# A change to a kernel

A Trainium2 kernel in raw Bass. Each change is traced through the code before it is run; then its result is given, and at the end why.

## The inputs

The reference program's inputs, by name, type and shape:

~~~text
L0_attn_x: float32 [4, 512, 128]
L0_attn_W_dq: float32 [64, 128]
L0_attn_W_uq: float32 [128, 64]
L0_attn_W_dkv: float32 [64, 128]
L0_attn_W_uk: float32 [128, 64]
L0_attn_W_uv: float32 [128, 64]
L0_attn_W_o: float32 [128, 128]
L0_ffn_router_w: float32 [128, 8]
L0_ffn_w0_kernel: float32 [8, 128, 688]
L0_ffn_w1_kernel: float32 [8, 128, 688]
L0_ffn_wo_kernel: float32 [8, 688, 128]
L1_attn_Wq: float32 [128, 128]
L1_attn_Wk: float32 [128, 128]
L1_attn_Wv: float32 [128, 128]
L1_attn_Wo: float32 [128, 128]
L1_attn_bo: float32 [128]
L1_ffn_Wr1: float32 [128, 32]
L1_ffn_br1: float32 [32]
L1_ffn_Wr2: float32 [32, 8]
L1_ffn_br2: float32 [8]
L1_ffn_Ws1: float32 [128, 512]
L1_ffn_bs1: float32 [512]
L1_ffn_Ws2: float32 [512, 128]
L1_ffn_bs2: float32 [128]
L1_ffn_We1: float32 [8, 128, 512]
L1_ffn_be1: float32 [8, 512]
L1_ffn_We2: float32 [8, 512, 128]
L1_ffn_be2: float32 [8, 128]
~~~

## The kernel

This version passes the check below. Parts that the changes do not touch are left out, as marked.

~~~python
from contextlib import ExitStack
import concourse.bass as bass
from concourse import mybir
F32 = mybir.dt.float32
F32R = mybir.dt.float32r
BF16 = mybir.dt.bfloat16
ALU = mybir.AluOpType
ACT = mybir.ActivationFunctionType
AX = mybir.AxisListType.X
P = 128
BATCH, SEQ, C = 4, 512, 128
TOK = BATCH * SEQ
TILES = TOK // P
# ... lines 14 to 16 left out
G, E = 8, 8
GTOK = TOK // G
CAP = (int(2.0 * GTOK / E) + 3) // 4 * 4
HID0 = 688
HCH = -(-HID0 // P)
HP = 8 * -(-HID0 // (8 * HCH))
HSZ = [min(HP, HID0 - HP * c) for c in range(HCH)]
SLOTS = E * CAP
SPLITS0 = HCH // 2
SPLIT_AT = {HCH - SPLITS0 + k: slice(2 * HP * k, min(2 * HP * (k + 1), HID0)) for k in range(SPLITS0)}
OUT0 = [2, 3, 4, 7]
DOWN0 = [4, 7]
TURN = [2, 4]
RING0 = 4
EP = SLOTS // P
HID1 = 512
ICH = HID1 // P
# ... lines 34 to 40 stand in the diff
HD = C // NH
KVL = 64
QUADS = NH // 4
UNITS = BATCH * QUADS
SCALE = float(HD) ** -0.5
NEG = -1e30
MROW = 3 * HD
MAXIMA = [(r, blocks) for r in range(4) for blocks in ((QT - 2, 0), (QT - 1,), (1,))]
NMAX = len(MAXIMA)
MAX_FIRST = [0, 2, 3, 5, 6, 8, 9, 10]
MAX_SECOND = {0: 1, 2: 4, 4: 7, 7: 11}
WEIGH = [(kt, q, q + (SEQ - P * kt) // 2) for kt in range(QT) for q in (P * kt, P * kt + (SEQ - P * kt) // 2)][:5]
WEIGH_LAST = [(QT - 2, SEQ - P, SEQ), (QT - 1, SEQ - P, SEQ)]
VW = 32
F1_LOADS = 6
EARLY = 4 * SLOTS // HID1
SPLIT_ORDER = [("up", e) for e in range(EARLY)] + [("router", 0)] + [("up", e) for e in range(EARLY, E1)] + \
# ... lines 58 to 66 left out
def constants():
# ... lines 68 to 83 left out
    part("q_lo")[:, 0] = np.where(lane // HD == 1, -1.0, 0.0)
    part("k_lo")[:, 0] = np.where(lane // HD == 2, -1.0, np.where((lane == MROW) | (lane == MROW + 1), 1.0, 0.0))
    part("k_one")[:, 0] = np.where((lane == MROW) | (lane == MROW + 1), 1.0, 0.0)
    return t
class Chain:
    def __init__(self, eng, sem):
        self.eng, self.sem, self.n, self.i, self.per = eng, sem, 0, None, 0
    def step(self, ins):
        self.need(self.mark(ins))
    def mark(self, ins):
        ins.then_inc(self.sem, 1)
        self.n += 1
        return self.n
    def need(self, n):
        self.eng.wait_ge(self.sem, n if self.i is None else self.i * self.per + n)
    def loop(self, i, per):
        self.i, self.per, self.start = i, per, self.n
# ... lines 101 to 104 left out
def program(nc, a, const, out):
    ctx = ExitStack()
    with ctx:
# ... lines 108 to 118 left out
        def const_part(name, rows=P):
            lo, hi = CONST_AT[name]
            return K[0:rows, lo:hi]
        IDENT, IOTA = const_part("ident"), const_part("iota")
# ... lines 123 to 131 left out
        X = sb("X", [P, TILES, C])
# ... lines 133 to 146 left out
        lg, ex, raw, eq, key, m1, rest, m2, place = [te("r_" + n) for n in
                                                   "lg ex raw eq key m1 rest m2 place".split()]
# ... lines 149 to 197 left out
        part, total = eo_f[:, TOK:TOK + 512], eo_f[:, TOK + 512:TOK + 1024]
        wT = eo_f[0:VW, TOK + 1024:TOK + 1024 + TOK // 2].bitcast(BF16)
        awk, at = {}, 0
        for n, rows, cols in (("dq", KVL, C), ("uq", C, KVL), ("dkv", KVL, C), ("uk", C, KVL), ("uv", C, KVL),
                              ("o", C, C), ("q1", C, C), ("k1", C, C), ("v1", C, C), ("o1", C, C),
                              ("uqT", KVL, C), ("woT0", C, C), ("mqT", C, C), ("keffT", KVL, C), ("veff", KVL, C), ("be1_rows", E1 * ICH, P), ("be2_rows", E1, C)):
            awk[n] = eo_f[0:rows, at:at + cols]
# ... lines 205 to 207 left out
        wq_rep = sb("wq_rep", [P, NH, 4, HD])
        wk_rep = sb("wk_rep", [P, NH, 4, HD])
# ... lines 210 to 222 left out
        prod = wide_part(0, 2 * NH * NH * HD).rearrange("p (s x) -> p s x", s=2)
        pvp = wide_part(4, 2 * NH * HD * NH).rearrange("p (s x) -> p s x", s=2)
# ... lines 225 to 228 left out
        vT_t = eo_f[:, 1024:1024 + 4 * C].rearrange("p (s d h) -> p s d h", s=4, d=HD)
        sc_t = eo_f[:, 1536:1536 + 4 * NH * NH].rearrange("p (s q k) -> p s q k", s=4, q=NH)
        pr_t = eo_f[:, 2560:2560 + 4 * NH * NH].rearrange("p (s q k) -> p s q k", s=4, q=NH)
        hmax, hsum, hrec = [sb(n, [P, 4, NH]) for n in ("hmax", "hsum", "hrec")]
        pvs = sb("pvs", [P, 2, NH, HD])
        heads_d = nc.dram_tensor("heads_d", (BATCH, NH, SEQ, HD), F32).ap()
        orec = sb("orec", [P, 16])
        otmp = sb("otmp", [P, 16, HD])
        prepared = [(uqT, KVL, C), (woT0, C, C), (wq_rep[:, :, 0:3, :], C, C), (mqT, C, C), (keffT, KVL, C), (veff, KVL, C),
                    (wk_rep[:, :, 0:3, :], C, C), (wv[:, :], C, C)] + \
                   [(wqkv[:, C * n:C * n + C], C, C) for n in range(3)] + \
                   [(woT1[:, :], C, C), (be1c[:, :, :].rearrange("p e c -> p (e c)"), P, E1 * ICH), (be2c[:, :], P, E1)]
        repeated = (2, 6)
        pairs = [ctx.enter_context(nc.psum_tensor(f"banks{n}", [P, 2, 512], F32)) for n in range(4)]
        B = [pairs[n // 2][:, n % 2, :] for n in range(8)]
        x_in, ident_in, const_in, aw_in, f0_in, f1_in, consts_up, zeros_up, x_out = [
            sem(n) for n in "x_in ident_in const_in aw_in f0_in f1_in consts_up zeros_up x_out".split()]
        vec_self, act_self, pool_self = sem("vec_self"), sem("act_self"), sem("pool_self")
        prep_ps, prep_sb = sem("prep_ps"), sem("prep_sb")
        ln = sems("ln", "var std xn xt_ps xt xl")
        split_h, split_l, d1_in = sem("split_h"), sem("split_l"), sem("d1_in")
        mx0 = sems("mx0", "w_in0 w_in1 wo_in0 wo_in1 wh wl oh ol m1 p1 m1c p2 gates gt cmb ei el hh rest")
        F0 = ("logits shifted ex disp disp_ps up gelu hid down eo eot_ps eot ct_ps ct out x")
# ... lines 252 to 258 stand in the diff
            s["half"] = half
            s["split"] = {3: 0, 5: 1}.get(half)
            s["pass"] = {0: 0, 2: 1}.get(half)
        def projected(n):
            return 2 + n if isinstance(n, int) and n < 6 else 6
        block = ctx.enter_context(nc.Block())
        def head_products(u, slot, q0, q1):
            n = q1 - q0
            q4 = qk_t[:, slot, 0:C].rearrange("p (q d) -> p q d", q=NH)[:, q0:q1, :].unsqueeze(2).to_broadcast([P, n, NH, HD])
            k4 = qk_t[:, slot, C:2 * C].rearrange("p (k d) -> p k d", k=NH).unsqueeze(1).to_broadcast([P, n, NH, HD])
            return prod[:, slot % 2, :].rearrange("p (q k d) -> p q k d", q=NH, k=NH)[:, q0:q1, :, :], q4, k4
        def expert_weights(n):
            which, e = SPLIT_ORDER[n]
            if which == "router":
                return wr1[:, :], wr1_h[:, :], wr1_l[:, :]
            if which == "up":
# ... lines 275 to 283 left out
        def _(sp):
            sp.dma_start(IDENT, const[:, 0:P]).then_inc(ident_in, 16)
# ... lines 286 to 330 left out
            def mixing(s):
                with sp.Fori(0, BATCH) as i:
                    for n in range(4):
                        sp.wait_ge(s["o"], 4 * i + n + 1)
                        sp.dma_start(heads_d[bass.ds(i, 1), :, P * n:P * n + P, :].rearrange("b h p d -> p (b h) d"),
                                     o_all[:, bass.ds(4 * i + n, 1), :].rearrange("p t (h d) -> p (t h) d", h=NH))\
                          .then_inc(s["o_out"], 16)
                    sp.wait_ge(s["o_out"], 64 * i + 64)
                    rows = heads_d[bass.ds(i, 1), :, :, :].rearrange("b h s d -> (b h s d)")
                    sp.dma_start(o_rows[:, bass.ds(4 * i, 4), :], rows.rearrange("(t p c) -> p t c", p=P, c=C))\
                      .then_inc(s["rows"], 16)
# ... lines 342 to 358 left out
        def _(pool):
# ... lines 360 to 365 left out
            def first_low(s):
                pool.wait_ge(mx0["wh"], SPLITS0 * (E * s["pass"] + 1))
                pool.tensor_tensor(w_l[0][:, :, :], w_f[0], w_h[:, :, :].bitcast(F32), ALU.subtract).then_inc(mx0["wl"], SPLITS0)
            def low_parts(s):
                def pair(i, last=False):
                    for n in range(2):
                        e = E * s["pass"] + 2 * i + n
                        for k, (rows, c) in enumerate(((HP, slice(0, HCH - 1)), (HSZ[-1], slice(HCH - 1, HCH)))):
                            pool.wait_ge(mx0["oh"], 2 * e + k + 1)
                            pool.tensor_tensor(wo_l[n][0:rows, c, :], wo_s[n][0:rows, c, :], wo_h[0:rows, n, c, :].bitcast(F32),
                                               ALU.subtract).then_inc(mx0["ol"], 1)
                        if not (last and n == 1):
                            gate(4 * i + 2 * n + 2, 1 - n)
                            for k, hc in enumerate(SPLIT_AT.values()):
                                pool.wait_ge(mx0["wh"], SPLITS0 * (e + 1) + k + 1)
                                pool.tensor_tensor(w_l[1 - n][:, :, hc], w_f[1 - n][:, :, hc], w_h[:, :, hc].bitcast(F32),
                                                   ALU.subtract).then_inc(mx0["wl"], 1)
                def gate(t, half):
                    rows = wide[:, bass.ds(t, 2), :].rearrange("p t (e c) -> p t e c", e=E)
                    dst = cmb[:, 2 * half:2 * half + 2, :].rearrange("p t (e c) -> p t e c", e=E)
                    pool.tensor_tensor(dst, rows, rest[:, bass.ds(t, 2), :].unsqueeze(3).to_broadcast([P, 2, E, CAP]), ALU.mult)\
# ... lines 387 to 392 left out
                pair(E // 2 - 1, last=True)
            def values(s):
                def fill(b, j):
                    pool.tensor_copy(va[j][:, :, :, 0:HD],
                                     vtok[:, bass.ds(4 * b, 4), 4 * HD * j:4 * HD * (j + 1)]
                                     .rearrange("p t (r d) -> p t r d", r=4)).then_inc(s["va"], 1)
                pool.wait_ge(s["v"], 4)
                for j in range(4):
                    ins = pool.memset(va[j][:, :, :, :], 0.0)
                ch.step(ins)
                for j in range(4):
                    pool.memset(va[j][:, :, :, HD:HD + 1], 1.0)
                for j in range(4):
                    fill(0, j)
                with pool.Fori(0, 3) as i:
                    for j in range(4):
                        pool.wait_ge(s["pv"], 4 * i + j + 1)
                        fill(i + 1, j)
            def mixing(s):
# ... lines 412 to 423 stand in the diff
                        pool.wait_ge(s["pv_free"], u - 1)
                    p4 = pr_t[:, j, :, :].unsqueeze(2).to_broadcast([P, NH, HD, NH])
                    v4 = vT_t[:, j, :, :].unsqueeze(1).to_broadcast([P, NH, HD, NH])
                    pool.tensor_tensor(pvp[:, j % 2, :].rearrange("p (q d k) -> p q d k", q=NH, d=HD), p4, v4, ALU.mult)\
                        .then_inc(s["pv"], 1)
                def step(u, j, first=False, last=False):
                    if not last:
# ... lines 431 to 437 stand in the diff
                    step(u, u)
                with pool.Fori(1, BATCH - 1) as i:
                    for n in range(4):
                        step(4 * i + n, n)
                for n in range(4):
                    step(12 + n, n, last=(n == 3))
                weigh(15, 3)
            def bias_row(s):
                pool.wait_ge(ln["xt"], BLOCKS * s["half"] + 1)
                pool.memset(h1[RH:RH + 1, :], 1.0).then_inc(s["ones_row"], 1)
            def split_weights():
                for n in range(SPLITS):
                    full, hi, lo = expert_weights(n)
                    pool.wait_ge(split_h, n + 1)
                    pool.tensor_tensor(lo, full, hi.bitcast(F32), ALU.subtract).then_inc(split_l, 1)
                pool.wait_ge(split_l, SPLITS)
            def mixture1(s):
                bias_row(s)
                for k in range(BLOCKS * ICH):
                    pool.wait_ge(s["silu"], k + 1)
                    pool.tensor_tensor(hid_l[:, k % RING, :], hid_f[:, k % RING, :],
                                       hid_h[:, k % RING, :].bitcast(F32), ALU.subtract).then_inc(s["rest_s"], 1)
                def add(i, e):
# ... lines 461 to 463 left out
                    if e == E - 1 and not (isinstance(i, int) and i == 0):
                        pool.wait_ge(s["out"], i)
                    pool.tensor_tensor(total if e == E - 1 else part, part, wout[:, e % 2, :], ALU.add).then_inc(s["sum"], 1)
                for e in range(1, E):
                    add(0, e)
                with pool.Fori(1, BLOCKS) as i:
                    for e in range(1, E):
                        add(i, e)
# ... lines 472 to 481 left out
        def _(act):
# ... lines 483 to 493 left out
            def high_weights(first, last):
                for n in range(first, last):
# ... lines 496 to 499 left out
            def take(k):
                dst, rows, cols = prepared[k]
                act.wait_ge(prep_ps, k + 1)
                src = B[k % 2][0:rows, 0:cols]
                if k in repeated:
                    src = src.rearrange("p (h d) -> p h d", h=NH).unsqueeze(2).to_broadcast([P, NH, 3, HD])
                act.activation(dst, src, ACT.Copy).then_inc(prep_sb, 1)
            def mixture0(s, first):
                norm(s)
                act.wait_ge(s["shifted"], 1)
                act.activation(ex[:, :, :], lg[:, :, :], ACT.Exp).then_inc(s["ex"], 1)
                act.activation(unused[:, :], IDENT[0:1, 0:1], ACT.Gelu_apprx_tanh)
# ... lines 512 to 530 left out
                def high(c, i, n, first, last):
                    if c < 2:
                        rows, cc = ((HP, slice(0, HCH - 1)), (HSZ[-1], slice(HCH - 1, HCH)))[c]
                        if c == 0:
                            act.wait_ge(mx0[f"wo_in{n}"], 32 * (i + 1) + 16 * E * s["pass"])
                        act.activation(wo_h[0:rows, n, cc, :], wo_s[n][0:rows, cc, :], ACT.Copy).then_inc(mx0["oh"], 1)
                    elif c == 2 and not (first and n == 0):
                        outputs(i if n else i - 1, 1 - n)
                    elif c in SPLIT_AT and not (last and n == 1):
# ... lines 540 to 543 left out
                def pair(i, first=False, last=False):
                    for n in range(2):
                        for c in range(HCH):
# ... lines 547 to 551 left out
                            high(c, i, n, first, last)
# ... lines 553 to 557 left out
                pair(E // 2 - 1, last=True)
# ... lines 559 to 568 left out
            def mixture1(s):
# ... lines 570 to 575 left out
                act.activation(ex[:, :, :], lg[:, :, :], ACT.Exp).then_inc(s["ex"], 1)
# ... lines 577 to 589 left out
                def expert(i, e):
                    for c in range(ICH):
                        hidden(BLOCKS * ICH + E * ICH * i + ICH * e + c, (ICH * e + c) % RING, e, c, c + 1 < ICH)
                        if c == 1:
                            act.wait_ge(s["wb_ps"], E * i + e + 1)
                            if not (isinstance(i, int) and i == 0 and e < 2):
# ... lines 596 to 608 left out
            def attention(s):
                norm(s)
                def hi(n, k):
                    act.wait_ge(s["a_full"], n + 1)
                    if isinstance(n, int) and 2 <= n < 6:
                        act.wait_ge(s["a_free"], n - 1)
                    act.activation(qk_hi[:, k, :], B[projected(n)], ACT.Identity, bias=(K_ONE if k else 0.0)).then_inc(s["a_hi"], 1)
                def max_hi(n, u, j):
                    act.wait_ge(s["a_full"], n + 1)
                    if not (isinstance(u, int) and u == 0):
                        act.wait_ge(s["nm_dma"], 32 * u)
                    act.activation(nm[:, 0, :], B[6][0:4, :], ACT.Identity, scale=-1.0).then_inc(s["nm_hi"], 1)
                def step(u, j, base, do):
                    n = base
                    for x in range(8):
                        kt, rp = x // 2, x % 2
                        q0 = P * kt
                        act.wait_ge(s["st"], 8 * u + x + 1)
                        act.activation(pt[:, kt, 2 * rp:2 * rp + 2, q0:SEQ], pairs[1 + rp][:, :, q0:SEQ],
                                       ACT.Exp, scale=SCALE).then_inc(s["exp"], 1)
                        if x in (0, 4) and "a" in do:
                            hi(n, x // 4)
                            n += 1
                        if x == 1 and "o" in do:
                            act.wait_ge(s["pv"], u)
                            act.activation(osb, B[7], ACT.Copy).then_inc(s["os"], 1)
                        if x == 2 and "m" in do:
                            max_hi(n, u + 1, (j + 1) % 4)
                            n += 1
# ... lines 638 to 642 left out
                    act.activation(vtok[:, 4 * q:4 * q + 4, :].rearrange("p t c -> p (t c)"), B[2 + q], ACT.Copy)\
                       .then_inc(s["v"], 1)
                step(0, 0, 7, "am")
                with act.Fori(0, 3) as i:
                    for n in range(4):
                        step(4 * i + 1 + n, (1 + n) % 4, 10 + 16 * i + 4 * n, "amo")
                step(13, 1, 58, "mo")
                norm_std(0, TILES - QT)
                step(14, 2, 60, "mo")
                step(15, 3, 62, "o")
                act.wait_ge(s["pv"], UNITS)
                act.activation(osb, B[7], ACT.Copy).then_inc(s["os"], 1)
                norm_std(TILES - QT, TILES)
            def mixing(s):
                norm(s)
                def evacuate(u, j):
# ... lines 659 to 665 stand in the diff
                       .then_inc(s["qkv"], 1)
                def exponentials(u, j):
                    act.wait_ge(s["sub"], u + 1)
                    act.activation(pr_t[:, j, :, :], sc_t[:, j, :, :], ACT.Exp, scale=SCALE).then_inc(s["ex"], 1)
                def turned(b):
                    act.wait_ge(s["ot_ps"], b + 1)
                    act.activation(o_T[:, :], B[6], ACT.Copy).then_inc(s["ot"], 1)
                for u in range(2):
                    evacuate(u, u)
                for u in range(5):
                    evacuate(u + 2, (u + 2) % 4)
                    exponentials(u, u % 4)
# ... lines 678 to 691 stand in the diff
                turned(BATCH - 1)
                norm_std(TILES - 4, TILES)
            norm_std(0, TILES)
            mixture0(PH[0], True)
            attention(PH[1])
            mixture0(PH[2], False)
            mixture1(PH[3])
            mixing(PH[4])
            mixture1(PH[5])
        @block.vector
        def _(dve):
            ch = Chain(dve, vec_self)
            def bc(col, n=E):
                return col.unsqueeze(2).to_broadcast([P, TILES, n])
            def bce(row):
                return row.unsqueeze(1).to_broadcast([P, TILES, E])
            def tables():
                dve.wait_ge(ident_in, 16)
                dve.wait_ge(const_in, 32)
                dve.tensor_copy(ident_b[:, :], IDENT)
# ... lines 712 to 716 left out
            def norm_stats(t0, t1):
# ... lines 718 to 725 left out
                dve.tensor_scalar(std[:, t0:t1], mv[:, t0:t1, 1], EPS, None, ALU.add).then_inc(ln["var"], 1)
            def norm_apply(t0, t1, part):
                dve.wait_ge(ln["std"], part)
                ch.step(dve.reciprocal(rstd[:, t0:t1], std[:, t0:t1]))
                for t in range(t0, t1):
                    dve.tensor_scalar(XN[:, t, :], X[:, t, :], mv[:, t, 0:1], rstd[:, t:t + 1], ALU.subtract, ALU.mult)\
                       .then_inc(ln["xn"], 1)
            def norm(s):
                for q in range(BLOCKS):
                    dve.wait_ge(ln["xt"], BLOCKS * s["half"] + q + 1)
                    cols = slice(512 * q, 512 * q + 512)
                    dve.tensor_tensor(XTL[:, cols], B[q % 2], XTH[:, cols].bitcast(F32), ALU.subtract)\
                       .then_inc(ln["xl"], 1)
            def softmax(s, bank):
                dve.wait_ge(s["logits"], 1)
                lps = bank[:, 0:TILES * E].rearrange("p (t e) -> p t e", e=E)
                ch.step(dve.tensor_reduce(top[:, :], lps, AX, ALU.max))
                dve.tensor_tensor(lg[:, :, :], lps, bc(top[:, :]), ALU.subtract).then_inc(s["shifted"], 1)
                dve.wait_ge(s["ex"], 1)
                ch.step(dve.tensor_reduce(sm[:, :], ex[:, :, :], AX, ALU.add))
                ch.step(dve.reciprocal(rs[:, :], sm[:, :]))
                ch.step(dve.tensor_tensor(raw[:, :, :], ex[:, :, :], bc(rs[:, :]), ALU.mult))
            def first_max(src, gate, one_hot):
                ch.step(dve.tensor_reduce(gate[:, :], src[:, :, :], AX, ALU.max))
                ch.step(dve.tensor_tensor(eq[:, :, :], src[:, :, :], bc(gate[:, :]), ALU.is_equal))
                ch.step(dve.tensor_tensor(key[:, :, :], eq[:, :, :], bce(REV), ALU.mult))
                ch.step(dve.tensor_reduce(km[:, :], key[:, :, :], AX, ALU.max))
                ch.step(dve.tensor_tensor(one_hot[:, :, :], key[:, :, :], bc(km[:, :]), ALU.is_equal))
            def kept(ps, one_hot):
                ch.step(dve.scalar_tensor_tensor(one_hot[:, :, :], ps, float(CAP), one_hot[:, :, :], ALU.is_lt, ALU.mult))
            def place_of(ps, one_hot, at):
                return dve.scalar_tensor_tensor(at[:, :, :], ps, 1.0, one_hot[:, :, :], ALU.add, ALU.mult)
            def mixture0(s, first):
# ... lines 759 to 765 left out
                ch.step(dve.scalar_tensor_tensor(rest[:, :, :], m1[:, :, :], 0.5, raw[:, :, :], ALU.is_lt, ALU.mult))
# ... lines 767 to 775 left out
                ch.step(dve.tensor_tensor(m2[:, :, :], m2[:, :, :], bc(some2[:, :]), ALU.mult))
# ... lines 777 to 780 left out
                dve.tensor_tensor(place[:, :, :], place[:, :, :], key[:, :, :], ALU.add).then_inc(mx0["gates"], 1)
                dve.wait_ge(mx0["gates"], s["pass"] + 1)
                def gate_table():
                    ch.step(dve.tensor_tensor(m1[:, :, :], m1[:, :, :], bc(gate1[:, :]), ALU.mult))
                    ch.step(dve.tensor_tensor(m2[:, :, :], m2[:, :, :], bc(gate2[:, :]), ALU.mult))
                    dve.tensor_tensor(rest[:, :, :], m1[:, :, :], m2[:, :, :], ALU.add).then_inc(mx0["gt"], 1)
                def low_inputs(g):
                    dve.wait_ge(mx0["ei"], G * s["pass"] + g + 1)
                    dve.tensor_tensor(ei_l[:, :, g, :], B[5 + g % 2].rearrange("p (e c) -> p e c", e=E),
                                      ei_h[:, :, g, :].bitcast(F32), ALU.subtract).then_inc(mx0["el"], 1)
                for t in range(TILES):
                    dve.tensor_tensor(wide[:, t, :].rearrange("p (e c) -> p e c", e=E),
                                      IOTA.unsqueeze(1).to_broadcast([P, E, CAP]),
                                      place[:, t, :].unsqueeze(2).to_broadcast([P, E, CAP]), ALU.is_equal).then_inc(s["disp"], 1)
# ... lines 795 to 799 left out
                with dve.Fori(0, E // 2) as i:
                    for n in range(2):
                        for c in range(HCH):
# ... lines 803 to 806 left out
                            dve.tensor_tensor(hid0_f[0:m, ring, :], hid0_f[0:m, ring, :], B[2 + c % 2][0:m, :], ALU.mult)\
                               .then_inc(s["hid"], 1)
                            dve.wait_ge(mx0["hh"], E * HCH * s["pass"] + k + 1)
                            dve.tensor_tensor(hid0_l[0:m, ring, :], hid0_f[0:m, ring, :], hid0_h[0:m, ring, :].bitcast(F32),
                                              ALU.subtract).then_inc(mx0["rest"], 1)
# ... lines 812 to 822 left out
            def add_half(s, q, ps):
                dve.wait_ge(s["out"], q + 1)
                xq = X[:, 4 * q:4 * q + 4, :].rearrange("p t c -> p (t c)")
                ins = dve.scalar_tensor_tensor(xq, ps, 0.5, xq, ALU.mult, ALU.add)
                ins.then_inc(s["x"], 1)
                dve.wait_ge(s["x"], q + 1)
            def mixture1(s):
# ... lines 830 to 832 left out
                ch.step(dve.scalar_tensor_tensor(rest[:, :, :], m1[:, :, :], -2.0, raw[:, :, :], ALU.mult, ALU.add))
                first_max(rest, gate2, m2)
                dve.tensor_tensor(e2t[:, :], gate2[:, :], gate1[:, :], ALU.subtract).then_inc(s["dlt"], 1)
                dve.wait_ge(s["e2"], 1)
                ch.step(dve.tensor_scalar(dent[:, :], e2t[:, :], 1.0, None, ALU.add))
                ch.step(dve.reciprocal(w1t[:, :], dent[:, :]))
                ch.step(dve.tensor_tensor(w2t[:, :], w1t[:, :], e2t[:, :], ALU.mult))
                ch.step(dve.tensor_tensor(m1[:, :, :], m1[:, :, :], bc(w1t[:, :]), ALU.mult))
                ch.step(dve.tensor_tensor(m2[:, :, :], m2[:, :, :], bc(w2t[:, :]), ALU.mult))
                ch.step(dve.tensor_tensor(rest[:, :, :], m1[:, :, :], m2[:, :, :], ALU.add))
                for n in range(WPARTS - 1):
                    ch.step(dve.tensor_copy(m1_b[:, :, :], rest[:, :, :]))
                    ch.step(dve.tensor_copy(wpad[:, :, E * n:E * n + E], m1_b[:, :, :]))
                    ch.step(dve.tensor_tensor(rest[:, :, :], rest[:, :, :], wpad[:, :, E * n:E * n + E], ALU.subtract))
                dve.tensor_copy(wpad[:, :, E * (WPARTS - 1):E * WPARTS], rest[:, :, :]).then_inc(s["wpad"], 1)
                for i in range(BLOCKS):
                    dve.wait_ge(s["down"], i + 1)
                    dve.tensor_scalar(shared[:, 512 * i:512 * i + 512], B[SHARED_BANK[i]], be2c[:, E:E1], None, ALU.add)\
                       .then_inc(s["shared"], 1)
                def low(i, e, c):
# ... lines 853 to 856 left out
                    dve.tensor_tensor(hid_l[:, k, :], hid_f[:, k, :], hid_h[:, k, :].bitcast(F32),
                                      ALU.subtract).then_inc(s["rest"], 1)
# ... lines 859 to 862 left out
                def weigh(i, e):
                    dve.wait_ge(s["down"], BLOCKS + E * i + e + 1)
                    dve.wait_ge(s["wb"], E * i + e + 1)
                    if e > 2 or not (isinstance(i, int) and i == 0) and e < 2:
                        dve.wait_ge(s["sum"], (E - 1) * i + e - 2 + (e < 2))
                    dve.scalar_tensor_tensor(wout[:, e % 2, :], B[6 + e % 2], be2c[:, e:e + 1], wb[:, e % 2, :],
                                             ALU.add, ALU.mult).then_inc(s["wout"], 1)
                    if e == 0:
                        if not (isinstance(i, int) and i == 0):
                            dve.wait_ge(s["sum"], (E - 1) * i)
                        dve.wait_ge(s["wout"], E * i + 1)
                        dve.tensor_tensor(part, wout[:, 0, :], shared[:, bass.ds(512 * i, 512)], ALU.add)
                def add_out(i):
                    dve.wait_ge(s["out"], i + 1)
                    xq = X[:, bass.ds(4 * i, 4), :].rearrange("p t c -> p (t c)")
                    dve.scalar_tensor_tensor(xq, B[5], 0.5, xq, ALU.mult, ALU.add).then_inc(s["x"], 1)
                def block(i, first=False, last=False):
                    for e in range(E):
                        nxt = (i, e + 1) if e + 1 < E else (i + 1, 0)
                        more = e + 1 < E or not last
# ... lines 883 to 891 left out
                        if last and s["half"] + 1 < len(PH):
# ... lines 893 to 904 left out
                block(BLOCKS - 1, last=True)
# ... lines 906 to 910 left out
            def attention(s):
                def split(n, u, j, k):
# ... lines 913 to 915 left out
                    dve.scalar_tensor_tensor(dst[j], qk_hi[:, k, :].bitcast(F32), lo, B[projected(n)], ALU.mult, ALU.add)\
                       .then_inc(s["a_free"], 1)
                def max_lo(n, u, j):
                    dve.wait_ge(s["nm_hi"], u + 1)
                    dve.scalar_tensor_tensor(nm[:, 1, :], B[6][0:4, :], -1.0, nm[:, 0, :].bitcast(F32),
                                             ALU.mult, ALU.subtract).then_inc(s["nm"], 1)
                    dve.wait_ge(s["nm"], u + 1)
                    dve.sem_inc(s["a_free"], 1)
                def maxima(u, j, g):
# ... lines 925 to 927 left out
                    for qt in blocks:
                        ins = dve.tensor_reduce(mx[:, j % 2, qt, r:r + 1], B[g % 2][:, at:at + P * (qt + 1)], AX, ALU.max)
                        at += P * (qt + 1)
                    ins.then_inc(s["mx"], 1)
                def heads_out(n, u):
                    dve.wait_ge(s["a_full"], n + 1)
                    if not (isinstance(u, int) and u == 0):
                        dve.wait_ge(s["heads"], u)
                    o = B[6].rearrange("p (k v) -> p k v", v=VW)
                    ch.step(dve.reciprocal(orec[:, :], o[:, :, HD]))
                    rec = orec[:, :].unsqueeze(2).to_broadcast([P, 16, HD])
                    dve.tensor_tensor(otmp[:, :, :], o[:, :, 0:HD], rec, ALU.mult).then_inc(s["a_free"], 1)
                def heads_add(n, u, b, j):
                    dve.wait_ge(s["a_free"], n + 1)
                    o4 = otmp[:, :, :].rearrange("p (t r) d -> p t (r d)", r=4)
                    cols = slice(4 * HD * j, 4 * HD * (j + 1))
                    xs = X[:, bass.ds(4 * b, 4), cols]
                    dve.tensor_tensor(xs, xs, o4, ALU.add).then_inc(s["heads"], 1)
                def step(u, b, j, base, do):
                    n = base
                    for x in range(8):
                        if "b" in do:
                            maxima(u + 2, (j + 2) % 4, MAX_FIRST[x])
                        if x == 7 and "o" in do:
                            heads_add(n - 1, u - 1, b if j else b - 1, (j + 3) % 4)
                        if x in (1, 5) and "a" in do:
                            split(n, u + 3, (j + 3) % 4, x // 4)
                            n += 1
                        if x == 3 and "m" in do:
                            max_lo(n, u + 1, (j + 1) % 4)
                            n += 1
                        if x == 6 and "o" in do:
                            heads_out(n, u - 1)
                            n += 1
                        if "b" in do and x in MAX_SECOND:
                            maxima(u + 2, (j + 2) % 4, MAX_SECOND[x])
# ... lines 964 to 974 left out
                with dve.Fori(0, 3) as i:
                    ch.loop(i, 4)
# ... lines 977 to 982 left out
                norm_stats(0, done)
                step(14, 3, 2, 60, "mo")
                norm_apply(0, done, parts)
                step(15, 3, 3, 62, "o")
                heads_out(63, UNITS - 1)
                heads_add(63, UNITS - 1, 3, 3)
                dve.wait_ge(s["heads"], UNITS)
                norm_stats(done, TILES)
                norm_apply(done, TILES, parts)
            def mixing(s):
                def outputs(u, j):
                    dve.wait_ge(s["pv"], u + 1)
                    p4 = pvp[:, j % 2, :].rearrange("p (q d k) -> p q d k", q=NH, d=HD)
                    dve.tensor_reduce(pvs[:, j % 2, :, :], p4, AX, ALU.add).then_inc(s["pv_free"], 1)
                def divide(u, j):
                    dve.wait_ge(s["pv_free"], u + 1)
# ... lines 999 to 1038 stand in the diff
                    ch.end(BATCH - 2)
                step(13, 1)
                dve.wait_ge(s["x"], BATCH - 2)
                norm_stats(0, TILES - 8)
                step(14, 2)
                norm_apply(0, TILES - 8, parts)
# ... lines 1045 to 1051 stand in the diff
                add_out(BATCH - 1)
                dve.wait_ge(s["x"], BATCH)
                norm_stats(TILES - 4, TILES)
                norm_apply(TILES - 4, TILES, parts)
            dve.wait_ge(x_in, 64)
            mixture0(PH[0], True)
            attention(PH[1])
            mixture0(PH[2], False)
            mixture1(PH[3])
            mixing(PH[4])
            mixture1(PH[5])
        @block.tensor
        def _(pe):
            pe.wait_ge(ident_in, 16)
            w = awk
            gives = [(0, None, w["uq"]), (0, None, w["o"]),
                     (1, w["dq"], uqT),
# ... lines 1069 to 1075 left out
            def give(k):
                need, lhsT, rhs = gives[k]
                _, rows, cols = prepared[k]
                if need > 0:
                    pe.wait_ge(prep_sb, need)
                o = B[k % 2][0:rows, 0:cols]
                if lhsT is None:
                    ins = pe.transpose(o, rhs, IDENT[0:rhs.shape[0], 0:rhs.shape[0]])
# ... lines 1084 to 1086 left out
            def norm(s):
                for t in range(TILES):
# ... lines 1089 to 1093 left out
                    ins = pe.transpose(B[(t // 4) % 2][:, P * (t % 4):P * (t % 4) + P], XN[:, t, :], IDENT)
# ... lines 1095 to 1102 left out
            def mixture0(s, first):
# ... lines 1104 to 1153 left out
                def pair(i, first=False):
                    for n in range(2):
                        xin = [v[:, bass.ds(2 * i + n, 1), :, :].rearrange("p e g c -> p (e g c)") for v in (ei_h, ei_l)]
                        for c in range(HCH):
# ... lines 1158 to 1169 left out
                            if c in TURN:
                                k = TURN.index(c)
                                pe.wait_ge(mx0["cmb"], G * s["pass"] + 2 * i + n + 1)
                                for ep in range(EP):
                                    ins = pe.transpose(B[5 + k][:, P * ep:P * ep + P],
                                                       cmb[:, 2 * n + k, P * ep:P * ep + P], IDENT)
# ... lines 1176 to 1183 left out
                def slots_turn(g):
                    if g >= 2:
                        pe.wait_ge(s["eot"], g - 1)
                    for ep in range(EP):
                        ins = pe.transpose(B[g % 2][:, P * ep:P * ep + P], eo[:, g, 2 * ep:2 * ep + 2, :].rearrange("p e c -> p (e c)"), IDENT)
# ... lines 1189 to 1202 left out
            def mixture1(s):
# ... lines 1204 to 1217 left out
                def up(k, block, e, c):
                    if not (isinstance(k, int) and k < ICH):
# ... lines 1220 to 1241 left out
                for t in range(TILES):
                    if t % 4 == 0 and t >= 8:
                        pe.wait_ge(s["wt"], t // 4 - 1)
                    ins = pe.transpose(B[(t // 4) % 2][0:VW, P * (t % 4):P * (t % 4) + P], wpad[:, t, :], IDENT)
# ... lines 1246 to 1249 left out
                def up_next(i, e, c):
                    if c == 1 and not (isinstance(i, int) and i == 0 and e == 0):
# ... lines 1252 to 1256 left out
                def turn(i):
                    pe.wait_ge(s["sum"], (E - 1) * (i + 1))
                    if not (isinstance(i, int) and i == 0):
                        pe.wait_ge(s["x"], i)
                    for k in range(4):
                        ins = pe.transpose(B[5][:, P * k:P * k + P], total[:, P * k:P * k + P], IDENT)
                    ins.then_inc(s["out"], 1)
                def block(i, first=False, last=False):
                    for e in range(E):
                        for c in range(ICH):
                            if e + 1 < E:
                                up_next(i, e + 1, c)
                            elif not last:
# ... lines 1270 to 1282 left out
                block(BLOCKS - 1, last=True)
                turn(BLOCKS - 1)
            def attention(s):
# ... lines 1286 to 1288 left out
                def project(n, b, j, k):
                    if not (isinstance(n, int) and n < 6):
                        pe.wait_ge(s["a_free"], n)
                    w = (wq_rep, wk_rep)[k][:, 4 * j:4 * j + 4, :, :].rearrange("p r s d -> p (r s d)")
                    pe.matmul(B[projected(n)], w, XT[:, bass.ds(SEQ * b, SEQ)], start=True, stop=True).then_inc(s["a_full"], 1)
                def max_rows(n, u, j):
                    pe.wait_ge(s["a_free"], n)
                    pe.wait_ge(s["mx"], NMAX * (u + 1) + 1)
                    for qt in range(QT):
                        ins = pe.transpose(B[6][0:4, P * qt:P * qt + P], mx[:, j % 2, qt, :], IDENT)
                    ins.then_inc(s["a_full"], 1)
                def heads_turn(n, u):
                    pe.wait_ge(s["a_free"], n)
                    pe.wait_ge(s["os"], u + 1)
                    for qt in range(QT):
                        ins = pe.transpose(B[6][:, P * qt:P * qt + P], osb[:, P * qt:P * qt + P], IDENT)
# ... lines 1305 to 1324 left out
                def rows(u, j, g):
                    rows_mask(u, g)
                    rows_scores(j, g)
                def scores(u, j, x, beside=None):
                    kt, rp = x // 2, x % 2
                    q0 = P * kt
                    if not (isinstance(u, int) and u == 0 and x < 2):
                        pe.wait_ge(s["exp"], 8 * u + x - 1)
                    for k in range(2):
                        pe.matmul(pairs[1 + rp][:, k, q0:q0 + P], ident_b[:, :], mask_kq_b[:, :],
                                  start=True, stop=False, skip_group_check=True)
                    if beside is not None:
                        rows_scores(*beside)
                    for k in range(2):
                        r = 2 * rp + k
                        h = slice(32 * r, 32 * r + 32)
                        ins = pe.matmul(pairs[1 + rp][:, k, q0:SEQ], ks[j][h, P * kt:P * kt + P], qs[j][h, q0:SEQ],
                                        start=False, stop=True, skip_group_check=True)
                    ins.then_inc(s["st"], 1)
                def weigh(u, j, kt, q0, q1):
                    if kt == 0 and q0 == 0:
                        pe.wait_ge(s["va"], u + 1)
                        if not (isinstance(u, int) and u == 0):
# ... lines 1348 to 1352 left out
                    if kt == QT - 1:
                        ins.then_inc(s["pv"], 1)
                def step(u, b, j, base, do):
                    n = base
                    pe.wait_ge(s["a_free"], base)
                    pe.wait_ge(s["nm_dma"], 32 * (u + 1))
                    for x in range(8):
                        if "b" in do:
                            rows_mask(u + 2, MAX_FIRST[x])
                        scores(u, j, x, ((j + 2) % 4, MAX_FIRST[x]) if "b" in do else None)
                        if x == 0 and "a" in do:
                            project(n, b + 1 if j else b, (j + 3) % 4, 0)
                            n += 1
                        if x == 2 and "m" in do:
                            max_rows(n, u + 1, (j + 1) % 4)
                            n += 1
                        if x == 4 and "a" in do:
                            project(n, b + 1 if j else b, (j + 3) % 4, 1)
                            n += 1
                        if x == 6 and "o" in do:
                            heads_turn(n, u - 1)
                            n += 1
                        if "b" in do and x in MAX_SECOND:
                            rows(u + 2, (j + 2) % 4, MAX_SECOND[x])
                        if x < 2 and "o" in do:
                            weigh(u - 1, (j + 3) % 4, *WEIGH_LAST[x])
                        if x > 2:
                            weigh(u, j, *WEIGH[x - 3])
                for n in range(6):
                    project(n, 0, n // 2, n % 2)
                pe.wait_ge(s["a_free"], 2)
                for g in range(NMAX):
                    rows(0, 0, g)
# ... lines 1386 to 1391 left out
                for g in range(NMAX):
                    rows(1, 1, g)
# ... lines 1394 to 1400 left out
                step(15, 3, 3, 62, "o")
                for x in range(2):
                    weigh(UNITS - 1, 3, *WEIGH_LAST[x])
                heads_turn(63, UNITS - 1)
            def mixing(s):
                norm(s)
                def project(b):
                    pe.wait_ge(s["rows"], 16 * b + 16)
                    for k in range(4):
                        ins = pe.transpose(B[6][:, P * k:P * k + P], o_rows[:, 4 * b + k, :], IDENT)
                    ins.then_inc(s["ot_ps"], 1)
                    pe.wait_ge(s["ot"], b + 1)
                    if b > 0:
                        pe.wait_ge(s["x"], b)
                    for k in range(4):
                        o = B[7][:, P * k:P * k + P]
# ... lines 1417 to 1430 stand in the diff
            attention(PH[1])
            mixture0(PH[2], False)
            mixture1(PH[3])
            mixing(PH[4])
            mixture1(PH[5])
INPUTS = ["L0_attn_x", "L0_attn_W_dq", "L0_attn_W_uq", "L0_attn_W_dkv", "L0_attn_W_uk", "L0_attn_W_uv", "L0_attn_W_o",
          "L0_ffn_router_w", "L0_ffn_w0_kernel", "L0_ffn_w1_kernel", "L0_ffn_wo_kernel",
          "L1_attn_Wq", "L1_attn_Wk", "L1_attn_Wv", "L1_attn_Wo", "L1_attn_bo",
          "L1_ffn_Wr1", "L1_ffn_br1", "L1_ffn_Wr2", "L1_ffn_br2", "L1_ffn_Ws1", "L1_ffn_bs1", "L1_ffn_Ws2", "L1_ffn_bs2",
          "L1_ffn_We1", "L1_ffn_be1", "L1_ffn_We2", "L1_ffn_be2"]
def kernel(**inputs):
    import numpy as np
    import concourse.bacc as bacc
    from concourse.bass_utils import run_bass_kernel_spmd
    nc = bacc.Bacc("TRN2", target_bir_lowering=False, num_devices=1)
    arrays, args = {}, {}
# ... lines 1447 to 1456 left out
~~~

## The check

Each version is built for the chip and then run in the instruction-level simulator with its race detector on. The run must end, and the outputs must be finite and agree with the reference within bounds. A version can fail by a data race, a semaphore race, a deadlock, NaN or inf, wrong values, a read of memory that it has not written, or a refusal by the build. The simulator fills memory that was never written with NaN and refuses most reads of bytes that still belong to an earlier tile.

## Change 1, to the kernel above

~~~diff
--- before.py
+++ after.py
@@ -34,7 +34,7 @@
 E1 = E + 1
 RH = C // 4
 RING = 8
-POOL_HEADS = 5
+POOL_HEADS = 4
 WPARTS = 3
 SHARED_BANK = [6, 7, 5, 4]
 NH = 16
@@ -252,7 +252,7 @@
         F1 = ("ones_row h1_ps h1 logits shifted ex dlt e2 wpad wt_ps wt wb_ps wb up silu hi rest_s rest down shared "
               "wout sum out x")
         AT = ("v_ps v va a_full a_hi a_free mx_ps mx nm_hi nm nm_dma st exp pv os heads")
-        MX = "qkv_ps qkv prod max sub ex pv_free pv o o_out rows ot_ps ot out_ps x"
+        MX = "qkv_ps qkv prod made sc_ps sub ex pv_free pv o o_out rows ot_ps ot out_ps x"
         PH = [sems("f0a", F0), sems("at0", AT), sems("f0b", F0),
               sems("f1a", F1), sems("at1", MX), sems("f1b", F1)]
         for half, s in enumerate(PH):
@@ -412,12 +412,8 @@
                 def products(u, j):
                     pool.wait_ge(s["qkv"], u + 1)
                     if not (isinstance(u, int) and u < 2):
-                        pool.wait_ge(s["max"], u - 1)
+                        pool.wait_ge(s["sc_ps"], u - 1)
                     pool.tensor_tensor(*head_products(u, j, NH - POOL_HEADS, NH), ALU.mult).then_inc(s["prod"], 1)
-                def less_max(u, j):
-                    pool.wait_ge(s["max"], u + 1)
-                    m3 = hmax[:, j, :].unsqueeze(2).to_broadcast([P, NH, NH])
-                    pool.tensor_tensor(sc_t[:, j, :, :], sc_t[:, j, :, :], m3, ALU.subtract).then_inc(s["sub"], 1)
                 def weigh(u, j):
                     pool.wait_ge(s["ex"], u + 1)
                     if not (isinstance(u, int) and u < 2):
@@ -431,7 +427,6 @@
                         products(u + 1, (j + 1) % 4)
                     if not first:
                         weigh(u - 1, (j + 3) % 4)
-                    less_max(u, j)
                 products(0, 0)
                 step(0, 0, first=True)
                 for u in range(1, 4):
@@ -659,7 +654,7 @@
                     act.wait_ge(s["qkv_ps"], u + 1)
                     if not (isinstance(u, int) and u < 4):
                         act.wait_ge(s["pv"], u - 3)
-                        act.wait_ge(s["max"], u - 3)
+                        act.wait_ge(s["sub"], u - 3)
                     act.activation(qk_t[:, j, :], B[2 + j % 2][:, 0:2 * C], ACT.Copy)
                     act.activation(vT_t[:, j, :, :].rearrange("p d h -> p h d"),
                                    B[2 + j % 2][:, 2 * C:3 * C].rearrange("p (h d) -> p h d", h=NH), ACT.Copy)\
@@ -678,14 +673,14 @@
                 with act.Fori(0, BATCH - 2) as i:
                     for n in range(4):
                         evacuate(4 * i + n + 7, (n + 3) % 4)
-                        exponentials(4 * i + n + 5, (n + 1) % 4)
                         if n == 2:
                             turned(i)
+                        exponentials(4 * i + n + 5, (n + 1) % 4)
                 for u in range(13, TILES):
                     if u + 2 < TILES:
                         evacuate(u + 2, (u + 2) % 4)
                     exponentials(u, u % 4)
-                    if u == 14:
+                    if u == 13:
                         norm_std(0, TILES - 8)
                 turned(BATCH - 2)
                 norm_std(TILES - 8, TILES - 4)
@@ -999,40 +994,42 @@
                     r3 = hrec[:, j, :].unsqueeze(2).to_broadcast([P, NH, HD])
                     dve.tensor_tensor(o_all[:, bass.ds(u, 1), :].rearrange("p t (q d) -> p (t q) d", q=NH),
                                       pvs[:, j % 2, :, :], r3, ALU.mult).then_inc(s["o"], 1)
-                def step(u, j, score=True, total=True, out=True):
-                    summed = ch.n
+                def step(u, j, score=True, exps=True, out=True):
+                    last, summed = (j + 3) % 4, ch.n
                     if score:
                         dve.wait_ge(s["qkv"], u + 1)
-                        made = ch.mark(dve.tensor_tensor(*head_products(u, j, 0, NH - POOL_HEADS), ALU.mult))
+                        if not (isinstance(u, int) and u < 2):
+                            dve.wait_ge(s["sc_ps"], u - 1)
+                        dve.tensor_tensor(*head_products(u, j, 0, NH - POOL_HEADS), ALU.mult).then_inc(s["made"], 1)
+                    if exps:
+                        dve.wait_ge(s["sc_ps"], u)
+                        scores = B[4 + (j + 1) % 2][:, 0:NH * NH].rearrange("p (q k) -> p q k", q=NH)
+                        top_of = ch.mark(dve.tensor_reduce(hmax[:, last, :], scores, AX, ALU.max))
                     if out:
                         ch.need(summed)
                         inverse = ch.mark(dve.reciprocal(hrec[:, (j + 2) % 4, :], hsum[:, (j + 2) % 4, :]))
+                    if exps:
+                        ch.need(top_of)
+                        m3 = hmax[:, last, :].unsqueeze(2).to_broadcast([P, NH, NH])
+                        dve.tensor_tensor(sc_t[:, last, :, :], scores, m3, ALU.subtract).then_inc(s["sub"], 1)
+                    if out:
                         outputs(u - 2, (j + 2) % 4)
-                    if score:
-                        ch.need(made)
-                        dve.wait_ge(s["prod"], u + 1)
-                        p4 = prod[:, j % 2, :].rearrange("p (q k d) -> p q k d", q=NH, k=NH)
-                        reduced = ch.mark(dve.tensor_reduce(sc_t[:, j, :, :], p4, AX, ALU.add))
-                    if out:
                         ch.need(inverse)
                         divide(u - 2, (j + 2) % 4)
-                    if score:
-                        ch.need(reduced)
-                        dve.tensor_reduce(hmax[:, j, :], sc_t[:, j, :, :], AX, ALU.max).then_inc(s["max"], 1)
-                    if total:
+                    if exps:
                         dve.wait_ge(s["ex"], u)
-                        ch.mark(dve.tensor_reduce(hsum[:, (j + 3) % 4, :], pr_t[:, (j + 3) % 4, :, :], AX, ALU.add))
+                        ch.mark(dve.tensor_reduce(hsum[:, last, :], pr_t[:, last, :, :], AX, ALU.add))
                 def add_out(b):
                     dve.wait_ge(s["out_ps"], b + 1)
                     xq = X[:, bass.ds(4 * b, 4), :].rearrange("p t c -> p (t c)")
                     dve.tensor_tensor(xq, B[7], xq, ALU.add).then_inc(s["x"], 1)
-                step(0, 0, total=False, out=False)
+                step(0, 0, exps=False, out=False)
                 step(1, 1, out=False)
                 step(2, 2)
                 step(3, 3)
                 step(4, 0)
                 with dve.Fori(0, BATCH - 2) as i:
-                    ch.loop(i, 16)
+                    ch.loop(i, 12)
                     for n in range(4):
                         step(4 * i + n + 5, (n + 1) % 4)
                     add_out(i)
@@ -1045,7 +1042,7 @@
                 step(15, 3)
                 step(16, 0, score=False)
                 add_out(BATCH - 2)
-                step(17, 1, score=False, total=False)
+                step(17, 1, score=False, exps=False)
                 dve.wait_ge(s["x"], BATCH - 1)
                 norm_stats(TILES - 8, TILES - 4)
                 norm_apply(TILES - 8, TILES - 4, parts)
@@ -1417,14 +1414,29 @@
                         pe.matmul(o, o_T[:, P * k:P * k + P], woT1[:, :], start=True, stop=False)
                         ins = pe.matmul(o, ones[:, :], bo_r[:, :], start=False, stop=True)
                     ins.then_inc(s["out_ps"], 1)
-                for t in range(TILES):
+                def queries(t):
                     pe.wait_ge(ln["xt"], BLOCKS * s["half"] + t // 4 + 1)
                     if t >= 2:
                         pe.wait_ge(s["qkv"], t - 1)
                     pe.matmul(B[2 + t % 2][:, 0:3 * C], xt_tile(t), wqkv[:, :], start=True, stop=True)\
                       .then_inc(s["qkv_ps"], 1)
-                    if t in (9, 13):
-                        project((t - 9) // 4)
+                def scores(u):
+                    pe.wait_ge(s["prod"], u + 1)
+                    pe.wait_ge(s["made"], u + 1)
+                    if u >= 2:
+                        pe.wait_ge(s["sub"], u - 1)
+                    p4 = prod[:, u % 2, :].rearrange("p (x d) -> p x d", d=HD)
+                    for d in range(HD):
+                        ins = pe.matmul(B[4 + u % 2][:, 0:NH * NH], IDENT, p4[:, :, d], start=(d == 0), stop=(d == HD - 1))
+                    ins.then_inc(s["sc_ps"], 1)
+                queries(0)
+                queries(1)
+                for u in range(TILES):
+                    if u + 2 < TILES:
+                        queries(u + 2)
+                    scores(u)
+                    if u in (7, 11):
+                        project((u - 7) // 4)
                 project(BATCH - 2)
                 project(BATCH - 1)
             mixture0(PH[0], True)
~~~

### Trace

1. Hunks in order.
 - `POOL_HEADS` goes from 5 to 4: Pool makes query heads 12..15 of `prod`, DVE makes 0..11.
 - `MX` loses `max` and gains `made` and `sc_ps`.
 - Pool `products` waits on `sc_ps`. `less_max` and its call are removed.
 - ACT `evacuate` waits on `sub` in place of `max`. `turned(i)` moves before `exponentials`, and the first `norm_std` moves from u=14 to u=13.
 - DVE `step` is rewritten: the maximum and the subtraction read PSUM banks 4 and 5 and write `hmax` and `sc_t`. The loop count goes from 16 to 12.
 - PE gets `queries` and `scores` (8 matmuls into B[4+u%2]), and `project` moves after scores 7 and 11.

2. Coverage of `prod`. DVE writes `[q0:q1]` = 0..12 and Pool writes `NH - POOL_HEADS, NH` = 12..16, 16 heads in all on 128 partitions. `scores(u)` waits `prod` u+1 and `made` u+1, so both parts have completed. Every element is written first.

3. Legality of the matmul. HD = 128/16 = 8, so `p4[:, :, d]` is 256 columns with a step of 8 elements, and the output `0:NH * NH` is 256 fp32, 1 KiB of a 2 KiB bank. The eight matmuls have start at d=0 and stop at d=7, with nothing else written to that bank between them. Per the Trainium skill's PSUM page, the first clears the written-bits of its bank and the rest add. The sum over d equals the removed `tensor_reduce(..., ALU.add)`. The declaration of `wide` is left out. `prod` feeds no matmul in the old code; gate reads `wide` with no bitcast, unlike the F32R tiles, which fits plain F32 beside IDENT.

4. DVE operands. `top_of` has one PSUM input. The subtraction has `scores` in PSUM and `m3` in SBUF, so one tensor input from PSUM, which the hardware allows. Bank index: in `step(u, j)` with j=u%4, `4 + (j + 1) % 2` is the parity of u-1. At u=1 it is bank 4, written by scores(0); at u=16, j=0 it is bank 5, written by scores(15). These match.

5. Is a bank overwritten while DVE still reads it? `scores(u)` waits `sub` u-1 from u=2, which is the subtraction for u-2 completed, the last read of that bank. `ch.need(top_of)` precedes the subtraction, so the reduce is done too. For bank entry, scores(0) needs `made` 1 and `prod` 1, which follow this layer's norm, so mixture1's readers of banks 4 and 5 are past. Other users here are B0/B1 (norm), B2/B3 (queries), B6/B7 (project); none shares a bank.

6. `prod` reuse. Pool and DVE for u≥2 both wait `sc_ps` u-1, meaning scores(u-2) has finished reading slot u%2. For u=2 that is 1, for u=15 it is 14. Closed on both writers.

7. `qk_t` reuse. `evacuate(u)` overwrites the slot of u-4, read by both multiplies of u-4. `sub` u-3 means sub(u-4) completed, which followed `sc_ps` u-3, whose matmuls waited for both `prod` and `made`. `vT_t` is still protected by `pv` u-3.

8. `sc_t`, `pr_t`, `hmax`. `sc_t` slot u-1 was last read by exponentials(u-5). DVE step u-1 already waited `ex` u-1, covering that. `pr_t` slot u was last read by Pool weigh(u-4) and DVE's sum for u-4: ACT's earlier `evacuate(u+2)` waited `pv` u-1, and for u=14 and u=15 evacuate(15) waited `pv` 12, for u=15 exactly weigh(11). The sum for u-4 was needed through `summed` in step u-2, before sub(u). With `less_max` gone, its wait on `max` protected only reads that have moved to DVE.

9. Chain counts. A full step marks `top_of`, `inverse` and the sum: three, times four is 12 per trip, matching `ch.loop(i, 12)`. `summed` at entry is the previous step's sum, hsum[u-2], which `inverse` reads. At trip 1, n=0 it becomes 12+start, the final mark of trip 0. The body of `end` is left out. Each `need` is met by increments of one in-order engine.

10. Does the start block? PE: queries 0, 1, 2, then scores(0). ACT evacuates 0, 1, 2, and its third needs queries(2), issued before scores(0). DVE makes 0 and 1, waits `sc_ps` 1, subtracts, then waits `ex` 1, which exponentials(0) gives. Pool makes 0 and 1, then products(2) needs `qkv` 3 and `sc_ps` 1. All are available. In general, evacuate(u+2) needs weigh(u-2) and sub(u-2), both from earlier exponentials and scores; queries(u+2) needs evacuate(u). No cycle forms.

11. Middle: the moved project. project(0) follows scores(7). ACT's `turned(0)` stands before exponentials(7), after evacuate(9), whose queries(9) preceded scores(7). `rows` needs `o` 4, from divide(3) in step 5. DVE step 8 needs `sc_ps` 8 and `ex` 8: scores(7) is ahead of project on PE, and turned(0) needs only the transposes. Then add_out(0) gets `out_ps` 1. project(1) after scores(11) needs `x` 1, which add_out(0) gives before step 9. Closed.

12. Tail: could the norm deadlock? exponentials(14) now needs sub from step 15, which stands after norm_apply(0, 8), which needs `std`. ACT gives norm_std at u=13, after exponentials(13) (sub 14, from step 14) and with norm_stats already issued after step 13. So the order holds; the old place would have blocked. exponentials(15) takes sub 16 from step 16, and DVE then waits `ex` 16. project(2) needs `o` 12 (step 13), turned(2) follows exponentials(15), then add_out(2), step 17 (divide(15)), norm of 8..11, turned(3), add_out(3). Every wait has an earlier source.

13. mixture1 begins on PE with norm over all 16 tiles, whose last inputs follow the reads of bank 4 in step 15 and bank 5 in step 16. Two semaphores are added and one dropped, so the growth is one.

14. Weighing. No fault was followed to a failure. The riskiest new access is PE reading `prod` while Pool and DVE refill it; `pool.wait_ge(s["sc_ps"], u - 1)` and its DVE twin close it. The remaining doubt is in the left-out dtype of `wide` and the body of `ch.end`. The version is expected to pass.

Verdict before the run: it passes the check (chance of passing: 86 in 100).

### Result

The version passed the check.

## Why change 1 passed

A near version deadlocked:

~~~text
DeadlockException: Deadlock detected!
simulate(): machine quiescent with 26 timeline(s) still parked — deadlock:
  core 0 I-10377: parked on SemWait { wait: SyncWait { sync_type: semaphore, id: 217, ant_name: Some("at1_made"), wait_mode: sem_ge_imm, wait_value: Some(16), wait_reg: None }, receive_overhead_ns: 12 }
  core 0 I-11686: parked on SemWait { wait: SyncWait { sync_type: semaphore, id: 223, ant_name: Some("at1_o"), wait_mode: sem_ge_reg, wait_value: None, wait_reg: Some("SP_tmp_284") }, receive_overhead_ns: 0 }
[cut]
~~~

From that version to this one:

~~~diff
--- before.py
+++ after.py
@@ -681,5 +681,5 @@
                         evacuate(u + 2, (u + 2) % 4)
                     exponentials(u, u % 4)
-                    if u == 14:
+                    if u == 13:
                         norm_std(0, TILES - 8)
                 turned(BATCH - 2)
~~~

The place most easily broken is the tail, where `sub` moved from Pool to DVE. `exponentials(14)` waits `act.wait_ge(s["sub"], u + 1)`, value 15. The 15th `sub` now comes from DVE `step(15, 3)`, queued after `norm_apply(0, TILES - 8, parts)`, which waits on `std` from ACT's `norm_std(0, TILES - 8)`. With `if u == 13:`, ACT issues that before `exponentials(14)`; `exponentials(13)` needs only `sub` 14, from `step(14, 2)`, ahead of `norm_apply`.

The near version kept `if u == 14:`. ACT then waited for `sub` 15 before giving `std`, and DVE waited for `std` before giving `sub` 15. The message fits: I-10377 is parked on `at1_made` reaching 16, the wait in `scores(15)`, and only `step(15, 3)` makes the 16th increment. I-11686 on `at1_o` is likely SP's output wait, held because `divide(13)` is in that step too. The ACT and DVE waits themselves are not in the printed part of the message.

In the original kernel u=14 was safe: Pool's `less_max(14)` gave `sub` 15 after `max` 15, from `step(14, 2)`, before `norm_apply`. The deciding rule comes from the code: each queue meets its waits in order.

The trace in hindsight. The forecast was right. Step 12 decided it: it traced `exponentials(14)` to step 15 behind `norm_apply`, and said "the old place would have blocked", which the near version's deadlock confirms. The recounts hold: three marks times four steps is 12 per trip, `pv` 12 is `weigh(11)`, `o` 12 comes from step 13, and 256 columns with a step of 8. Step 3 inferred the dtype of `wide`, whose declaration is not printed, step 9 left the body of `end` open, and step 12 relied on an unprinted `norm_std` body; the pass settles these for the simulator only. A run on a chip: not run.

To carry over. When a semaphore's producer moves to another engine's queue, list what that queue does before the new increment, and check in the unrolled tail that the waiting engine supplies those needs before it waits.
